# A change to a kernel

A Trainium2 kernel in Tile. Each change is traced through the code before it is run; then its result is given, and at the end why.

## The inputs

From the reference program:

~~~python
kernel_name = 'mk_adaln_d1_jaxref_r8_f4a0f6'
~~~

The reference program's inputs, by name, type and shape:

~~~text
L0_attn_x: float32 [2, 1024, 256]
L0_attn_Wq: float32 [256, 2048]
L0_attn_bq: float32 [2048]
L0_attn_Wk: float32 [256, 2048]
L0_attn_bk: float32 [2048]
L0_attn_Wv: float32 [256, 2048]
L0_attn_bv: float32 [2048]
L0_attn_Wo: float32 [2048, 256]
L0_attn_bo: float32 [256]
L0_ffn_wq_gate: int32 [704, 256]
L0_ffn_s_gate: float32 [704]
L0_ffn_wq_up: int32 [704, 256]
L0_ffn_s_up: float32 [704]
L0_ffn_wq_down: int32 [256, 704]
L0_ffn_s_down: float32 [256]
L0_c: float32 [2, 256]
L0_wmod: float32 [256, 1536]
~~~

## The kernel

This version passes the check below.

~~~python
from contextlib import ExitStack
import numpy as np
import concourse.bass as bass
import concourse.tile as tile
from concourse import mybir
from concourse.bass import ts
from concourse.masks import make_identity
from concourse._compat import with_exitstack
F32 = mybir.dt.float32
I32 = mybir.dt.int32
AF = mybir.ActivationFunctionType
ALU = mybir.AluOpType
PSUM = bass.MemoryType.PSUM
P = 128
B, S, D = 2, 1024, 256
H, DH = 16, 128
HID = 704
NT = S // P
KC = D // P
HG = 2
NG = H // HG
NF = (HID + P - 1) // P
FULL = (HID // P) * P
QB = 512
NB = S // QB
EPS = 1e-5
ZERO_POINT = 128.0
SCALE = DH ** -0.5
MASKED = -1e37
FLT_MAX = float(np.finfo(np.float32).max)
@with_exitstack
def adaln_block(ctx: ExitStack, tc: tile.TileContext, a, cos_d, sin_d, out):
    nc = tc.nc
    pool = lambda name, bufs, **k: ctx.enter_context(tc.tile_pool(name=name, bufs=bufs, **k))
    const = pool("const", 1)
    small = pool("small", 6)
    xnp = pool("xn", 4)
    fpool = pool("f", 2)
    rot = pool("rot", 2)
    ps_a = pool("ps_a", 2, space=PSUM)
    ps_o = pool("ps_o", 1, space=PSUM)
    ps_y = pool("ps_y", 1, space=PSUM)
    ps_sc = pool("ps_sc", 2, space=PSUM)
    x = [const.tile([P, NT, D], F32, name=f"x{b}") for b in range(B)]
    x_d = a["L0_attn_x"]
    R_BQ, R_BK, R_BV = 0, H, 2 * H
    cols = const.tile([P, 3 * H], F32, name="cols")
    sc = const.tile([P, B, KC], F32, name="sc")
    wmod = fpool.tile([P, 2, KC, 2 * D], F32, tag="f", name="wmod")
    wga = fpool.tile([P, KC, 2 * D], F32, tag="f", name="wga")
    def load_x(b, t, n, eng):
        eng.dma_start(x[b][:, t : t + n, :], x_d[b, :, t : t + n, :])
    nc.scalar.dma_start(sc, a["L0_c"])
    for n in range(KC):
        load_x(0, 2 * n, 2, nc.sync)
        half = slice(n * D, (n + 1) * D)
        nc.sync.dma_start(wmod[:, 0, :, half], a["L0_wmod"][0, :, :, half])
    nc.scalar.dma_start(cols, a["biases"])
    ident = const.tile([P, P], F32, name="ident")
    make_identity(nc, ident)
    ones = const.tile([P, P], F32, name="ones")
    nc.gpsimd.memset(ones, 1.0)
    warm_ps = ps_sc.tile([P, S], F32, tag="sc", name="warm_ps")
    for n in range(12):
        nc.tensor.matmul(warm_ps[:, :P], ones, ones, start=True, stop=True)
    warm = const.tile([P, 1], F32, name="warm")
    nc.scalar.activation(warm, ones[:, :1], AF.Silu)
    eps_t = const.tile([P, 1], F32, name="eps_t")
    nc.gpsimd.memset(eps_t, EPS)
    mask = const.tile([P, NT, P], F32, name="mask")
    nc.gpsimd.memset(mask, 0.0)
    nc.gpsimd.affine_select(
        out=mask[:, NT - 1, :],
        in_=mask[:, NT - 1, :],
        compare_op=ALU.is_ge,
        fill=MASKED,
        base=0,
        pattern=[[-1, P]],
        channel_multiplier=1,
    )
    modT = const.tile([P, 4, KC, B], F32, name="modT")
    gate = {
        (n, b): const.tile([P, D], F32, name=f"g{n}{b}") for n in ("a", "b") for b in range(B)
    }
    bo_bc = const.tile([P, D], F32, name="bo_bc")
    bvacc = const.tile([P, D], F32, name="bvacc")
    def modulation(which, pool, tag):
        pm = pool.tile([P, 512], F32, tag=tag, name=f"pm{which}")
        for n in range(2):
            for f in range(KC):
                at = (n * KC + f) * B
                for k in range(KC):
                    nc.tensor.matmul(
                        pm[:, at : at + B],
                        wmod[:, which // 2, k, n * D + f * P : n * D + (f + 1) * P],
                        sc[:, :, k],
                        start=(k == 0),
                        stop=(k == KC - 1),
                    )
        for n in range(2):
            nc.vector.tensor_scalar(
                modT[:, which + n].rearrange("p f b -> p (f b)"),
                pm[:, n * KC * B : (n + 1) * KC * B],
                float(n),
                None,
                ALU.add,
            )
    dram = pool("dram", 1, space=bass.MemoryType.DRAM)
    grow_d = dram.tile([B, 2 * D], F32, name="grow_d")
    def gates():
        pg = ps_a.tile([P, 512], F32, tag="a", name="pg")
        for k in range(KC):
            nc.tensor.matmul(pg[:B], sc[:, :, k], wga[:, k, :], start=(k == 0), stop=(k == KC - 1))
        sgn = rot.tile([P, QB], F32, tag="r1", name="sgn")[:B]
        nc.vector.tensor_scalar(sgn, pg[:B], 0.0, 2.0, ALU.is_ge, ALU.mult)
        mag = rot.tile([P, QB], F32, tag="r1", name="mag")[:B]
        nc.vector.tensor_scalar(mag, pg[:B], -1.0, None, ALU.mult)
        nc.vector.scalar_tensor_tensor(mag, pg[:B], 0.25, mag, ALU.max, ALU.max)
        nc.vector.scalar_tensor_tensor(mag, sgn, -1.0, mag, ALU.add, ALU.mult)
        nc.scalar.dma_start(grow_d, mag)
        for b in range(B):
            for m, n in enumerate(("a", "b")):
                nc.scalar.dma_start(
                    gate[n, b], grow_d[b : b + 1, m * D : (m + 1) * D].to_broadcast([P, D])
                )
    hpool = pool("hT", 1)
    wpool = pool("w", 2)
    vpool = pool("v", 2)
    qkpool = pool("qk", 2)
    ppool = pool("p", 3)
    ptpool = pool("pT", 1)
    opool = pool("attnT", 2)
    cos_t = hpool.tile([P, S], F32, tag="cs0", name="cos_t")
    sin_t = hpool.tile([P, S], F32, tag="cs1", name="sin_t")
    stats = {}
    def ln_stats(b, name, t):
        if t == 0:
            stats[b, name] = (
                small.tile([P, NT, 2], F32, tag="mv", name=f"mv_{name}{b}", bufs=2),
                small.tile([P, NT], F32, tag="rstd", name=f"rstd_{name}{b}", bufs=2),
            )
        st = small.tile([P, 6], F32, tag="st", name=f"st_{name}{b}_{t}")
        nc.vector.bn_stats(st, x[b][:, t, :])
        nc.vector.bn_aggr(stats[b, name][0][:, t, :], st)
    def ln_sqrt(b, name, t0, t1):
        mv, rstd = stats[b, name]
        nc.scalar.activation(rstd[:, t0:t1], mv[:, t0:t1, 1], AF.Sqrt, bias=eps_t)
    xns = {}
    def ln_scale(b, name, blk, part=range(4)):
        mv, rstd = stats[b, name]
        part = [4 * blk + j for j in part]
        some = slice(part[0], part[-1] + 1)
        nc.vector.reciprocal(rstd[:, some], rstd[:, some])
        for t in part:
            xn = xnp.tile([P, D], F32, tag="xn", name=f"xn_{name}{b}_{t}")
            nc.vector.tensor_scalar(
                xn, x[b][:, t, :], mv[:, t, 0:1], rstd[:, t : t + 1], ALU.subtract, ALU.mult
            )
            xns[b, name, t] = xn
    def ln_turn(b, name, blk, which, dest, split=False):
        for f in range(KC):
            pt = ps_a.tile([P, 512], F32, tag="a", name=f"ptx_{name}{b}_{blk}_{f}")
            for j in range(4):
                nc.tensor.transpose(
                    pt[:, ts(j, P)], xns[b, name, 4 * blk + j][:, ts(f, P)], ident
                )
            shift, scale = (modT[:, which + n, f, b : b + 1] for n in range(2))
            if split and f:
                nc.scalar.activation(dest[:, f, :], pt, AF.Identity, bias=shift, scale=scale)
            else:
                nc.vector.tensor_scalar(dest[:, f, :], pt, scale, shift, ALU.mult, ALU.add)
    wT = {
        n: const.tile([P, KC, w], F32, name=f"w{n}T")
        for n, w in (("gate", FULL), ("up", FULL), ("last", P))
    }
    wdT = [const.tile([P, NF, D], F32, name=f"wdT{b}") for b in range(B)]
    raws, sbc = {}, {}
    def ffn_scale_load():
        t = fpool.tile([P, 2 * HID], F32, tag="f", name="s_bc")
        nc.scalar.dma_start(t, a["scales"][:, : 2 * HID].to_broadcast([P, 2 * HID]))
        sbc.update(gate=t[:, :FULL], up=t[:, FULL : 2 * FULL], last=t[:, 2 * FULL :])
    def ffn_weight_load(n):
        if n == "gate":
            t = fpool.tile([P, KC * 2 * HID], I32, tag="f", name="raw")
            at = 0
            for m, w in (("gate", FULL), ("up", FULL), ("last", P)):
                raws[m] = t[:, at : at + KC * w].rearrange("p (k h) -> p k h", k=KC)
                at += KC * w
        nc.scalar.dma_start(raws[n], a[f"wq_{n}"])
    def ffn_weight_scale(n, k):
        nc.vector.scalar_tensor_tensor(
            wT[n][:, k, :], raws[n][:, k, :], -ZERO_POINT, sbc[n], ALU.add, ALU.mult
        )
    def ffn_down_load():
        raws["down"] = fpool.tile([P, NF, D], I32, tag="f", name="raw_down")
        nc.scalar.dma_start(raws["down"], a["wq_down"])
        sbc["down"] = xnp.tile([P, D], F32, tag="xn", name="s_down")
        nc.scalar.dma_start(sbc["down"], a["scales"][:, 2 * HID :].to_broadcast([P, D]))
    def ffn_down_scale(b, c):
        if c == 0:
            sd = sbc["down", b] = xnp.tile([P, D], F32, tag="xn", name=f"sd{b}")
            nc.vector.tensor_tensor(sd, sbc["down"], gate["b", b], ALU.mult)
        nc.vector.scalar_tensor_tensor(
            wdT[b][:, c : c + 2, :],
            raws["down"][:, c : c + 2, :],
            -ZERO_POINT,
            sbc["down", b].unsqueeze(1).to_broadcast([P, 2, D]),
            ALU.add,
            ALU.mult,
        )
    hT = {}
    def new_hT(b, blk):
        hT[b, blk] = hpool.tile([P, KC, QB], F32, tag=f"hT{blk}", name=f"hT{b}_{blk}")
        return hT[b, blk]
    def load_w(b, g, n):
        t = wpool.tile([P, KC, HG * DH], F32, tag=f"w{n}", name=f"w{n}_{b}{g}")
        nc.sync.dma_start(
            t, a[f"L0_attn_W{n}"][g]
        )
        weights[b, g][n] = t
    def load_proj(b, g):
        weights[b, g] = {}
        for n in ("q", "k", "v"):
            load_w(b, g, n)
    def load_out(b, g):
        t = wpool.tile([P, HG, D], F32, tag="wo", name=f"wo_{b}{g}")
        nc.sync.dma_start(
            t, a["L0_attn_Wo"][g]
        )
        if b == 0:
            for h in range(HG):
                c = R_BV + g * HG + h
                bw = small.tile([P, D], F32, tag="bw", name=f"bw_{g}{h}", bufs=2)
                nc.gpsimd.tensor_scalar(bw, t[:, h, :], cols[:, c : c + 1], None, ALU.mult)
                nc.gpsimd.tensor_tensor(bvacc, bvacc, bw, ALU.add)
        for h in range(HG):
            nc.gpsimd.tensor_tensor(t[:, h, :], t[:, h, :], gate["a", b], ALU.mult)
        weights[b, g]["o"] = t
    gbo = {}
    def bias_row():
        pb = ps_a.tile([P, 512], F32, tag="a", name="pbias")
        nc.tensor.matmul(pb[:, :D], ones, bvacc, start=True, stop=True)
        nc.vector.tensor_tensor(bo_bc, pb[:, :D], bo_bc, ALU.add)
        for b in range(B):
            gbo[b] = const.tile([P, D], F32, name=f"gbo{b}")
            nc.gpsimd.tensor_tensor(gbo[b], gate["a", b], bo_bc, ALU.mult)
    def add_bias(b, t):
        nc.gpsimd.tensor_tensor(x[b][:, t, :], x[b][:, t, :], gbo[b], ALU.add)
    vs, qks, outs, dens, rdens, probs, pTs = {}, {}, {}, {}, {}, {}, {}
    weights = {}
    def project_v(b, g, t):
        if t == 0:
            vs[b, g] = vpool.tile([P, NT, HG * DH], F32, tag="v", name=f"v_{b}{g}")
        pv = ps_a.tile([P, 512], F32, tag="a", name=f"pv_{b}{g}{t}")
        for j in range(2):
            n, r = divmod(t + j, QB // P)
            for k in range(KC):
                nc.tensor.matmul(
                    pv[:, ts(j, HG * DH)],
                    hT[b, n][:, k, ts(r, P)],
                    weights[b, g]["v"][:, k, :],
                    start=(k == 0),
                    stop=(k == KC - 1),
                )
        nc.scalar.copy(vs[b, g][:, t : t + 2, :].rearrange("p t d -> p (t d)"), pv)
    def project_qk(u, s, n):
        b, g, h = u
        head = g * HG + h
        if n == 0:
            qks[u, s] = qkpool.tile([P, S], F32, tag=f"{s}T", name=f"{s}T_{b}{g}{h}")
        dst = qks[u, s]
        pq = ps_a.tile([P, 512], F32, tag="a", name=f"p{s}_{b}{g}{h}{n}")
        for k in range(KC):
            nc.tensor.matmul(
                pq,
                weights[b, g][s][:, k, ts(h, DH)],
                hT[b, n][:, k, :],
                start=(k == 0),
                stop=(k == KC - 1),
            )
        c = (R_BQ if s == "q" else R_BK) + head
        sl, half = ts(n, QB), DH // 2
        r1 = rot.tile([P, QB], F32, tag="r1", name=f"r1_{s}{b}{g}{h}{n}")
        for to, of in ((slice(0, half), slice(half, DH)), (slice(half, DH), slice(0, half))):
            nc.scalar.activation(r1[to], pq[of], AF.Identity, bias=cols[of, c : c + 1])
        nc.gpsimd.tensor_tensor(r1, r1, sin_t[:, sl], ALU.mult)
        def rest():
            nc.vector.scalar_tensor_tensor(
                dst[:, sl], pq, cols[:, c : c + 1], cos_t[:, sl], ALU.add, ALU.mult
            )
            nc.gpsimd.tensor_tensor(dst[:, sl], dst[:, sl], r1, ALU.add)
        held.append(rest)
    held = []
    def release():
        for rest in held:
            rest()
        held.clear()
    def score(u, i):
        b, g, h = u
        tag = f"{b}{g}{h}{i}"
        qT, kT = qks[u, "q"], qks[u, "k"]
        L = (i + 1) * P
        if i == 0:
            dens[u] = small.tile([P, NT], F32, tag="den", name=f"den_{tag}", bufs=3)
            rdens[u] = small.tile([P, NT], F32, tag="rden", name=f"rden_{tag}", bufs=3)
        ps = ps_sc.tile([P, S], F32, tag="sc", name=f"ps_{tag}")
        for c in range(0, L, 512):
            e = min(L, c + 512)
            nc.tensor.matmul(ps[:, c:e], qT[:, ts(i, P)], kT[:, c:e], start=True, stop=True)
        nmax = small.tile([P, 1], F32, tag="nmax", name=f"nmax_{tag}")
        nc.vector.tensor_tensor_reduce(
            ps[:, :L],
            ps[:, :L],
            mask[:, NT - 1 - i :, :].rearrange("p t k -> p (t k)"),
            -SCALE,
            FLT_MAX,
            ALU.add,
            ALU.min,
            nmax,
        )
        return ps, nmax
    def expo(u, i, ps, nmax):
        b, g, h = u
        tag = f"{b}{g}{h}{i}"
        L = (i + 1) * P
        p = ppool.tile([P, S], F32, tag="p", name=f"p_{tag}")
        nc.scalar.activation(
            p[:, :L], ps[:, :L], AF.Exp, bias=nmax, scale=-1.0, accum_out=dens[u][:, i : i + 1]
        )
        probs[u, i] = p
    t32 = [const.tile([P, 4, 4, 4 * (j + 1), 32], F32, name=f"t32_{j}") for j in range(NB)]
    def turned(u, i):
        b, g, h = u
        blk, j = divmod(i, 4)
        p = probs.pop((u, i))
        nc.vector.transpose(
            t32[blk][:, :, j, : i + 1, :].rearrange("p c k b -> p k c b"),
            p[:, : (i + 1) * P].rearrange("p (k c a) -> p k c a", c=4, a=32),
        )
        if j < 3:
            return
        pT = ptpool.tile(
            [P, 4, 4, 4 * (blk + 1), 32], F32, tag=f"pT{blk}", name=f"pT_{b}{g}{h}{blk}"
        )
        pTs[u, blk] = pT
        for c in range(4):
            for r in range(4):
                nc.sync.dma_start(pT[ts(c, 32), r], t32[blk][ts(r, 32), c])
    pos = {}
    def values(u, blk, k0, k1):
        b, g, h = u
        if blk == 0 and k0 == 0:
            outs[u] = opool.tile([P, S], F32, tag="o", name=f"o_{b}{g}{h}")
        if k0 == 0:
            pos[u, blk] = ps_o.tile([P, 512], F32, tag="o", name=f"po_{b}{g}{h}{blk}")
        po = pos[u, blk]
        last = 4 * blk + 3
        pT = pTs[u, blk].rearrange("p r i k b -> p i r k b")
        for k in range(k0, k1):
            off = max(0, k - 4 * blk)
            nc.tensor.matmul(
                po[:, off * P :],
                vs[b, g][:, k, ts(h, DH)],
                pT[:, off:, :, k, :],
                start=(k == 0),
                stop=(k == last),
            )
        if k1 == last + 1:
            nc.scalar.copy(outs[u][:, ts(blk, QB)], po)
    banks = [(ps_y, "y"), (ps_o, "o"), (ps_a, "a"), (ps_a, "a")]
    turn = [0]
    def bank(name):
        pool, tag = banks[turn[0] % 4]
        turn[0] += 1
        return pool.tile([P, 512], F32, tag=tag, name=name)
    def project_out(u, t, late=False):
        b, g, h = u
        if t % 4 == 0:
            nc.vector.reciprocal(rdens[u][:, t : t + 4], dens[u][:, t : t + 4])
        name = f"py_{b}{g}{h}{t}"
        py = bank(name) if late else ps_y.tile([P, 512], F32, tag="y", name=name)
        nc.tensor.matmul(
            py[:, :D], outs[u][:, ts(t, P)], weights[b, g]["o"][:, h, :], start=True, stop=True
        )
        nc.vector.scalar_tensor_tensor(
            x[b][:, t, :], py[:, :D], rdens[u][:, t : t + 1], x[b][:, t, :], ALU.mult, ALU.add
        )
    h2s, gTs = {}, {}
    def new_h2(b, blk):
        tag = (f"hT{blk}", f"cs{blk}")[b]
        h2s[b, blk] = hpool.tile([P, KC, QB], F32, tag=tag, name=f"h2_{b}{blk}")
        return h2s[b, blk]
    def hidden(b, blk, c, late=True):
        if c == 0:
            gTs[b, blk] = fpool.tile([P, NF, QB], F32, tag="f", name=f"gT_{b}{blk}")
        last = c == NF - 1
        if late:
            pg = ps_sc.tile([P, S], F32, tag="sc", name=f"pgu_{b}{blk}{c}")
            pgs = [pg[:, ts(j, QB)] for j in range(2)]
        else:
            pgs = [
                ps_a.tile([P, 512], F32, tag="a", name=f"pgu_{b}{blk}{c}{j}") for j in range(2 - last)
            ]
        for pg, n in zip(pgs, ("gate",) if last else ("gate", "up")):
            for k in range(KC):
                nc.tensor.matmul(
                    pg,
                    wT["last"][:, k, :] if last else wT[n][:, k, ts(c, P)],
                    h2s[b, blk][:, k, :],
                    start=(k == 0),
                    stop=(k == KC - 1),
                )
        sg = ppool.tile([P, QB], F32, tag="p", name=f"sg_{b}{blk}{c}")
        if last:
            m = HID - FULL
            nc.scalar.activation(sg[m:], pgs[0][:m], AF.Silu)
            nc.vector.tensor_tensor(gTs[b, blk][:m, c, :], sg[m:], pgs[0][m:], ALU.mult)
        else:
            nc.scalar.activation(sg, pgs[0], AF.Silu)
            nc.vector.tensor_tensor(gTs[b, blk][:, c, :], sg, pgs[1], ALU.mult)
    def down(b, blk, j):
        t = blk * 4 + j
        pd = bank(f"pd_{b}{t}")
        for c in range(NF):
            m = min(P, HID - c * P)
            nc.tensor.matmul(
                pd[:, :D],
                gTs[b, blk][:m, c, ts(j, P)],
                wdT[b][:m, c, :],
                start=(c == 0),
                stop=(c == NF - 1),
            )
        yo = rot.tile([P, D], F32, tag="r1", name=f"yo_{b}{t}")
        nc.vector.tensor_tensor(yo, pd[:, :D], x[b][:, t, :], ALU.add)
        nc.sync.dma_start(out[b, ts(t, P), :], yo)
    units = [(b, g, h) for b in range(B) for g in range(NG) for h in range(HG)]
    N = len(units)
    def extras(n, i):
        if n == 0 and i == 2:
            gates()
        if n == 0 and i == 4:
            load_out(0, 0)
        if n == 0 and i == 6:
            modulation(2, ps_a, "a")
        if n == 2 and i == 7:
            ffn_scale_load()
        for m, name in ((3, "gate"), (5, "up"), (6, "last")):
            if n == m and i == 7:
                ffn_weight_load(name)
            if n == m + 1 and i in (2, 5):
                ffn_weight_scale(name, i // 4)
        if n in (4, 8) and i == 7:
            for t in range(4):
                load_x(1, n - 4 + t, 1, nc.scalar)
        if n == 10 and i == 7:
            ffn_down_load()
        if n in (11, 12) and i in (1, 3, 5):
            ffn_down_scale(n - 11, i - 1)
        if n == 13:
            ln_stats(1, "a", i)
        if n == 14 and i == 1:
            ln_sqrt(1, "a", 0, NT)
        for m, b, name in ((14, 1, "a"), (30, 0, "b")):
            if n == m and 2 <= i < 6:
                ln_scale(b, name, 0, (i - 2,))
            if n == m and i in (6, 7):
                if i == 6:
                    dest = new_hT(1, 0) if b else new_h2(0, 0)
                    ln_turn(b, name, 0, 0 if b else 2, dest)
                ln_scale(b, name, 1, ((0, 1), (2, 3))[i - 6])
            if n == m + 1 and i == 0:
                dest = new_hT(1, 1) if b else new_h2(0, 1)
                ln_turn(b, name, 1, 0 if b else 2, dest)
        if n == 14 and i == 5:
            bias_row()
        if n == 15:
            add_bias(0, i)
        if n == 20:
            add_bias(1, i)
        if n == 28:
            ln_stats(0, "b", i)
        if n == 29 and i == 1:
            ln_sqrt(0, "b", 0, NT)
    with tc.manual_schedule():
        nc.scalar.activation(
            sc.rearrange("p b k -> p (b k)"), sc.rearrange("p b k -> p (b k)"), AF.Silu
        )
        nc.scalar.activation(warm, eps_t, AF.Sqrt)
        weights[0, 0] = {}
        load_w(0, 0, "q")
        load_w(0, 0, "k")
        for t, t_d in ((cos_t, cos_d), (sin_t, sin_d)):
            nc.sync.dma_start(t[:, :QB], t_d[:, :QB])
        load_w(0, 0, "v")
        for t in (4, 6):
            load_x(0, t, 2, nc.sync)
        for t, t_d in ((cos_t, cos_d), (sin_t, sin_d)):
            nc.sync.dma_start(t[:, QB:], t_d[:, QB:])
        nc.sync.dma_start(wga, a["w_gates"])
        nc.sync.dma_start(wmod[:, 1], a["L0_wmod"][1])
        load_proj(*units[2][:2])
        nc.gpsimd.memset(bvacc, 0.0)
        for blk, t in enumerate(t32):
            for j in range(3):
                nc.gpsimd.memset(t[:, :, j, 4 * blk + j + 1 :, :], 0.0)
        for t in (0, 2):
            for j in range(2):
                ln_stats(0, "a", t + j)
            ln_sqrt(0, "a", t, t + 2)
            if t:
                ln_scale(0, "a", 0, (0, 1))
        modulation(0, ps_y, "y")
        ln_scale(0, "a", 0, (2, 3))
        ln_turn(0, "a", 0, 0, new_hT(0, 0), split=True)
        for s in ("q", "k"):
            project_qk(units[0], s, 0)
        for t in range(4, NT):
            ln_stats(0, "a", t)
        ln_sqrt(0, "a", 4, NT)
        for t in (0, 2):
            project_v(0, 0, t)
        held.pop(0)()
        ln_scale(0, "a", 1)
        held.pop(0)()
        ln_turn(0, "a", 1, 0, new_hT(0, 1), split=True)
        for s in ("q", "k"):
            project_qk(units[0], s, 1)
        nc.gpsimd.dma_start(bo_bc, a["L0_attn_bo"].to_broadcast([P, D]))
        for n, u in enumerate(units):
            b, g, h = u
            prev = units[n - 1] if n else None
            nxt = units[n + 1] if n + 1 < N else None
            nb, ng = (b, g + 1) if g + 1 < NG else (b + 1, 0)
            more = nb < B
            for i in range(NT):
                ps, nmax = score(u, i)
                if i >= 1:
                    turned(u, i - 1)
                elif prev:
                    turned(prev, NT - 1)
                expo(u, i, ps, nmax)
                if i < 4 and n > 1:
                    project_out(units[n - 2], 4 + i)
                if i >= 4 and prev:
                    project_out(prev, i - 4)
                release()
                if i in (1, 3, 4, 6) and nxt:
                    project_qk(nxt, *{1: ("q", 0), 3: ("k", 0), 4: ("q", 1), 6: ("k", 1)}[i])
                if i in (5, 6) and prev:
                    values(prev, 1, 4 * (i - 5), 4 * (i - 4))
                if i == 7 and prev:
                    values(u, 0, 0, 4)
                if n == 1 and i == 1:
                    values(prev, 0, 0, 4)
                if i in (0, 2):
                    if h == 0:
                        project_v(b, g, 4 + i)
                    elif more:
                        project_v(nb, ng, i)
                if not nxt and 1 <= i < 7:
                    hidden(0, 0, i - 1, late=False)
                extras(n, i)
                if i == 7 and h == 1:
                    if more:
                        load_out(nb, ng)
                    if n + 3 < N:
                        load_proj(*units[n + 3][:2])
        u, prev = units[-1], units[-2]
        turned(u, 7)
        for c in range(4):
            hidden(0, 1, c)
            project_out(prev, 4 + c, late=True)
            project_out(u, c, late=True)
        values(u, 1, 0, 8)
        hidden(0, 1, 4)
        for t in range(4, NT):
            project_out(u, t, late=True)
        hidden(0, 1, 5)
        for t in range(NT):
            ln_stats(1, "b", t)
        ln_sqrt(1, "b", 0, NT)
        down(0, 0, 0)
        ln_scale(1, "b", 0)
        down(0, 0, 1)
        down(0, 0, 2)
        ln_turn(1, "b", 0, 2, new_h2(1, 0))
        down(0, 0, 3)
        ln_scale(1, "b", 1)
        for c in range(NF):
            hidden(1, 0, c)
            if c == 0:
                ln_turn(1, "b", 1, 2, new_h2(1, 1))
            if c in (1, 2, 3, 4):
                down(0, 1, c - 1)
        for c in range(NF):
            hidden(1, 1, c)
            if c in (1, 2, 3, 4):
                down(1, 0, c - 1)
        for j in range(4):
            down(1, 1, j)
def _rotary_tables():
    f = np.float32
    inv = f(1.0) / f(10000.0) ** (np.arange(0, DH, 2, dtype=f) / f(DH))
    pos = np.outer(np.arange(S, dtype=f), inv).T
    cos, sin = np.cos(pos), np.sin(pos)
    return (
        np.ascontiguousarray(np.concatenate([cos, cos]).astype(f)),
        np.ascontiguousarray(np.concatenate([-sin, sin]).astype(f)),
    )
def kernel(**inputs):
    import concourse.bacc as bacc
    from concourse.bass_utils import run_bass_kernel_spmd
    nc = bacc.Bacc(
        "TRN2", target_bir_lowering=False, num_devices=1, dynamic_dma_scratch_size=4096
    )
    arrays, args = {}, {}
    def given(name, v):
        v = np.ascontiguousarray(v)
        arrays[name] = v
        return nc.dram_tensor(name, v.shape, mybir.dt.from_np(v.dtype), kind="ExternalInput").ap()
    v = {n: np.asarray(w) for n, w in inputs.items()}
    def by_partition(w, lead=0):
        n = w.shape[:lead]
        return np.moveaxis(w.reshape(*n, -1, P, w.shape[-1]), lead, lead + 1)
    args["L0_attn_x"] = given("in_x", by_partition(v["L0_attn_x"], 1))
    for n in "qkv":
        w = np.moveaxis(v[f"L0_attn_W{n}"].reshape(D, NG, HG * DH), 1, 0)
        args[f"L0_attn_W{n}"] = given(f"in_W{n}", by_partition(w, 1))
    args["L0_attn_Wo"] = given("in_Wo", by_partition(v["L0_attn_Wo"].reshape(NG, HG * DH, D), 1))
    biases = np.stack([v[f"L0_attn_b{n}"] for n in "qkv"]).reshape(3 * H, DH)
    args["biases"] = given("in_biases", biases.T)
    args["L0_attn_bo"] = given("in_bo", v["L0_attn_bo"].reshape(1, D))
    args["L0_c"] = given("in_c", np.moveaxis(v["L0_c"].reshape(B, KC, P), 2, 0))
    wmod = v["L0_wmod"].reshape(D, 2, 3, D)
    args["L0_wmod"] = given(
        "in_wmod", by_partition(np.moveaxis(wmod[:, :, :2], 1, 0).reshape(2, D, 2 * D), 1)
    )
    args["w_gates"] = given("in_w_gates", by_partition(wmod[:, :, 2].reshape(D, 2 * D)))
    gate, up, down = (v[f"L0_ffn_wq_{n}"].T for n in ("gate", "up", "down"))
    args["wq_gate"] = given("in_wq_gate", by_partition(gate[:, :FULL]))
    args["wq_up"] = given("in_wq_up", by_partition(up[:, :FULL]))
    args["wq_last"] = given(
        "in_wq_last", by_partition(np.concatenate([gate[:, FULL:], up[:, FULL:]], axis=1))
    )
    args["wq_down"] = given("in_wq_down", by_partition(np.concatenate([down, down[FULL:]])))
    sg, su, sd = (v[f"L0_ffn_s_{n}"] for n in ("gate", "up", "down"))
    args["scales"] = given(
        "in_scales", np.concatenate([sg[:FULL], su[:FULL], sg[FULL:], su[FULL:], sd])[None]
    )
    cos, sin = _rotary_tables()
    cos_d, sin_d = given("rotary_cos", cos), given("rotary_sin", sin)
    out = nc.dram_tensor("out_0", (B, S, D), F32, kind="ExternalOutput").ap()
    with tile.TileContext(nc) as tc:
        adaln_block(tc, args, cos_d, sin_d, out)
    r = run_bass_kernel_spmd(nc, [arrays], core_ids=[0])
    return r.results[0]["out_0"]
~~~

## The check

Each version is built for the chip and then run in the instruction-level simulator with its race detector on. The run must end, and the outputs must be finite and agree with the reference within bounds. A version can fail by a data race, a semaphore race, a deadlock, NaN or inf, wrong values, a read of memory that it has not written, or a refusal by the build. The simulator fills memory that was never written with NaN and refuses most reads of bytes that still belong to an earlier tile. Tile gives a tile its slot at its first write; tiles of one tag take their slots in the order in which the code first writes them, while other ready work may be reordered; a deadlock over slots is found when the kernel is built.

## Change 1, to the kernel above

~~~diff
--- before.py
+++ after.py
@@ -61,8 +61,10 @@
     ones = const.tile([P, P], F32, name="ones")
     nc.gpsimd.memset(ones, 1.0)
     warm_ps = ps_sc.tile([P, S], F32, tag="sc", name="warm_ps")
-    for n in range(12):
-        nc.tensor.matmul(warm_ps[:, :P], ones, ones, start=True, stop=True)
+    def warm_up(count):
+        for n in range(count):
+            nc.tensor.matmul(warm_ps[:, :P], ones, ones, start=True, stop=True)
+    warm_up(9)
     warm = const.tile([P, 1], F32, name="warm")
     nc.scalar.activation(warm, ones[:, :1], AF.Silu)
     eps_t = const.tile([P, 1], F32, name="eps_t")
@@ -97,6 +99,10 @@
                         start=(k == 0),
                         stop=(k == KC - 1),
                     )
+        pms[which] = pm
+    pms = {}
+    def shift_scale(which):
+        pm = pms[which]
         for n in range(2):
             nc.vector.tensor_scalar(
                 modT[:, which + n].rearrange("p f b -> p (f b)"),
@@ -111,16 +117,16 @@
         pg = ps_a.tile([P, 512], F32, tag="a", name="pg")
         for k in range(KC):
             nc.tensor.matmul(pg[:B], sc[:, :, k], wga[:, k, :], start=(k == 0), stop=(k == KC - 1))
-        sgn = rot.tile([P, QB], F32, tag="r1", name="sgn")[:B]
+        sgn = ppool.tile([P, S], F32, tag="p", name="sgn")[:B, :QB]
         nc.vector.tensor_scalar(sgn, pg[:B], 0.0, 2.0, ALU.is_ge, ALU.mult)
-        mag = rot.tile([P, QB], F32, tag="r1", name="mag")[:B]
+        mag = ppool.tile([P, S], F32, tag="p", name="mag")[:B, :QB]
         nc.vector.tensor_scalar(mag, pg[:B], -1.0, None, ALU.mult)
         nc.vector.scalar_tensor_tensor(mag, pg[:B], 0.25, mag, ALU.max, ALU.max)
         nc.vector.scalar_tensor_tensor(mag, sgn, -1.0, mag, ALU.add, ALU.mult)
-        nc.scalar.dma_start(grow_d, mag)
+        nc.sync.dma_start(grow_d, mag)
         for b in range(B):
             for m, n in enumerate(("a", "b")):
-                nc.scalar.dma_start(
+                nc.sync.dma_start(
                     gate[n, b], grow_d[b : b + 1, m * D : (m + 1) * D].to_broadcast([P, D])
                 )
     hpool = pool("hT", 1)
@@ -436,12 +442,11 @@
     units = [(b, g, h) for b in range(B) for g in range(NG) for h in range(HG)]
     N = len(units)
     def extras(n, i):
-        if n == 0 and i == 2:
-            gates()
         if n == 0 and i == 4:
             load_out(0, 0)
         if n == 0 and i == 6:
             modulation(2, ps_a, "a")
+            shift_scale(2)
         if n == 2 and i == 7:
             ffn_scale_load()
         for m, name in ((3, "gate"), (5, "up"), (6, "last")):
@@ -510,16 +515,20 @@
             if t:
                 ln_scale(0, "a", 0, (0, 1))
         modulation(0, ps_y, "y")
+        warm_up(3)
         ln_scale(0, "a", 0, (2, 3))
+        shift_scale(0)
         ln_turn(0, "a", 0, 0, new_hT(0, 0), split=True)
+        warm_up(5)
         for s in ("q", "k"):
             project_qk(units[0], s, 0)
         for t in range(4, NT):
             ln_stats(0, "a", t)
         ln_sqrt(0, "a", 4, NT)
+        held.pop(0)()
+        gates()
         for t in (0, 2):
             project_v(0, 0, t)
-        held.pop(0)()
         ln_scale(0, "a", 1)
         held.pop(0)()
         ln_turn(0, "a", 1, 0, new_hT(0, 1), split=True)
~~~

### Trace

1. The diff, hunk by hunk.
   - The warm-up loop becomes `warm_up(count)`. It is called with 9 here, still writing `warm_ps` (pool `ps_sc`, tag "sc", 2 bufs, two banks per tile).
   - `modulation` ends at `pms[which] = pm`. The two `tensor_scalar` writes of `modT` move into `shift_scale(which)`.
   - `gates`: `sgn` and `mag` move from `rot` "r1" (2 bufs) to `ppool` "p" (3 bufs, [128,1024] cut to `[:B, :QB]`). Five DMAs move from `nc.scalar` to `nc.sync`.
   - `extras`: `gates()` at n=0, i=2 is removed, and `shift_scale(2)` follows `modulation(2, ps_a, "a")`.
   - Prologue: `warm_up(3)`, `shift_scale(0)` and `warm_up(5)` are placed; `held.pop(0)()` and `gates()` now precede the two `project_v` calls.

2. Names. `gates` refers to `ppool`, which is assigned below it by `ppool = pool("p", 3)`. Is it bound at the call? `gates()` is called only inside `manual_schedule`, after that line, so the closure resolves. `pms = {}` is likewise executed before `modulation(0, ps_y, "y")`. `warm_up` captures `warm_ps` and `ones`, both created before it. All names are bound.

3. Late writes to `warm_ps`. Can its slot have passed to another tile before `warm_up(3)` or `warm_up(5)`? Tag "sc" is also first written by `score` and by the late form of `hidden`. The first `score` is in the unit loop, after both calls. So `warm_ps` holds slot 0 through 9+3+5 matmuls, `ps` of (0,0,0), i=0 takes slot 1, and i=1 takes the slot freed after the seventeenth matmul. Each matmul writes columns 0..127 with `start=True`, which the Trainium skill's PSUM page describes as clearing the written bits of the whole bank in the touched quadrants. No other accumulation group is open in that bank, because the live groups are in tiles of other pools, and live PSUM tiles do not share a bank. Nothing reads `warm_ps`. `ones` was memset before. This closes.

4. `pm` across its new gap. `modulation(0, ...)` fills columns 0..7 of the "y" tile: at = (n*2+f)*2 gives 0, 2, 4, 6, each with k=0 start and k=1 stop. A later start clears bits in the bank, but each earlier group has already stopped, so its data stay. Between this and `shift_scale(0)` stand `warm_up(3)` and `ln_scale(0, "a", 0, (2, 3))`, which allocate only "xn". Does another "y" tile come in between? The first is `project_out(prev, 0)` at n=1, i=4, far later. `shift_scale(0)` reads 0:4 and 4:8 and writes `modT[:, 0]` and `modT[:, 1]`.

5. `modT` before use. `ln_turn(0, "a", 0, 0, ...)` reads `modT[:, 0]` and `modT[:, 1]`, and it follows `shift_scale(0)`. `ln_scale` does not touch `modT`. For which=2, `shift_scale(2)` follows the matmuls directly, and the first reader is `ln_turn` at n=30. No read comes before its write.

6. `gates` inputs. `sc` after Silu is already consumed by `modulation(0)`. `wga` is loaded on sync by `nc.sync.dma_start(wga, a["w_gates"])`, printed before the call; PE merely waits there before `project_v`. The fpool "f" slots are `wmod` and `wga`; `s_bc` comes at n=2, after `modulation(2)` is done with `wmod` and `gates` with `wga`.

7. PSUM slots of "a" (2 bufs), the main suspicion for a cycle. Order: `ptx` f=0, `ptx` f=1, `pq` (q), `pq` (k), `pg`, `pv` t=0, `pv` t=2, then `ptx` of block 1. When `pg` is wanted, both slots are held by the two `pq` tiles.
   - `pq` (q) is freed by its two ACT reads and by the stt in the first `held.pop(0)()`, now placed just before `gates()`. That stt needs `pq`, `cols` and `cos_t`, and behind it in DVE order only `ln_stats` 4..7, whose x tiles are sync loads printed earlier.
   - So `pg` receives a slot; its DVE readers are the sgn, mag and max operations, after which it is free.
   - `pv` t=0 takes that slot, or the one of `pq` (k). If it must be the latter: the second pop is on DVE after `ln_scale(0, "a", 1)`, which needs `rstd` from `ln_sqrt(0, "a", 4, NT)`, put on ACT before the `pv` copies, and "xn" buffers whose transposes precede on PE. None of that needs `pv`.
   No cycle under either slot choice.

8. DVE order around `gates`: rest q, sgn, mag, max, stt, then `ln_scale`. The sgn operation waits for PE's `pg`. PE's `pg` waits for `wga`, `sc` and the slot freed by rest q, which stands earlier on DVE. No wait points at a later DVE instruction.

9. Tag "r1". With `sgn` and `mag` gone, the order is r1_q, r1_k, then the r1 tiles of block 1. r1_q is released by the GpSimd add of the first pop, and r1_k by the second pop. The pair for n=1 comes after both pops, so it is served. Had "r1" still carried `sgn` and `mag`, `mag` would have had to wait for r1_k, freed only by the second pop, which comes later on DVE; the move to "p" avoids that.

10. Tag "p" (3 bufs): `sgn`, `mag`, p at i=0, p at i=1. p at i=1 needs `sgn`'s slot, free after the last stt on DVE, or `mag`'s, free after the sync DMA to `grow_d`. Neither depends on p. The size [128,1024] matches the largest tile of the tag, so the space does not grow. Stale columns outside `[:B, :QB]` are not read: `expo` writes `p[:, :L]` and `turned` reads `p[:, : (i + 1) * P]`, the same extent.

11. Operands. `sgn` and `mag` begin at partition 0, so the stt with two SBUF inputs has one start quadrant. Each DVE operation has a single PSUM tensor input (`pg[:B]`). The source of the DRAM write is [2,512] and `grow_d` is [2,512].

12. The DMA queue move. Does the later load of `gate` read `grow_d` too early? The Trainium skill's DMA page says that the same queue does not order two DMAs and that a completion wait is required. `grow_d` is a tile of a DRAM pool, so Tile records the write-to-read dependency and emits that wait, independent of the issuing engine. Does sync stall into a cycle? Ahead of it are `wga`, `wmod[:, 1]` and `load_proj(0, 1)`, whose "w" slots are the second of two, free at that time. Behind it are `load_out` and the pT copies, on which `mag` does not depend. Both queues carry plain copies with no cast.

13. Consumers of `gate`: the first is `load_out(0, 0)` at n=0, i=4, on GpSimd, emitted after the moved `gates()`. Its `bvacc` was memset earlier. `bias_row` and `ffn_down_scale` are much later. The removed call in `extras` leaves no reader ahead of the writer.

14. The `held` list. The first pop still takes the q closure and the second the k closure; only the first moved, before `project_v`. The two block-1 closures remain for `release()` at n=0, i=0, and `score` at i=0..3 reads only columns under 512, written by the two pops.

15. Weighing. No dependency is reversed. The riskiest new access is `pg` taking an "a" slot in the prologue while both `pq` tiles are live; it is closed by `held.pop(0)()` standing immediately before `gates()`. The `modT` split closes on `shift_scale(0)` before `ln_turn`. The forecast is that the version passes, with a small residue for slot handling that the printed lines do not show.

Verdict before the run: it passes the check (chance of passing: 92 in 100).

### Result

The version passed the check.

## Why change 1 passed

A near version deadlocked:

~~~text
DeadlockException: Deadlock detected!
Tile pv_000_295 (needed by I-296, InstMatmult from kernel.py::264) is waiting for a slot of tag 'a' of pool 'ps_a' (bufs=2); all of that tag's slots are held by pg_280, pk_0000_258.
Tile mag_285 (needed by I-286, InstTensorScalarPtr from kernel.py::123) is waiting for a slot of tag 'r1' of pool 'rot' (bufs=2); all of that tag's slots are held by r1_k0000_261, sgn_283.
If the tiles on a line above must be live at the same time, raise bufs= for their tag or give some of them another tag.
  line 662, in kernel: with tile.TileContext(nc) as tc:
~~~

From that version to this one:

~~~diff
--- before.py
+++ after.py
@@ -118,7 +118,7 @@
         for k in range(KC):
             nc.tensor.matmul(pg[:B], sc[:, :, k], wga[:, k, :], start=(k == 0), stop=(k == KC - 1))
-        sgn = rot.tile([P, QB], F32, tag="r1", name="sgn")[:B]
+        sgn = ppool.tile([P, S], F32, tag="p", name="sgn")[:B, :QB]
         nc.vector.tensor_scalar(sgn, pg[:B], 0.0, 2.0, ALU.is_ge, ALU.mult)
-        mag = rot.tile([P, QB], F32, tag="r1", name="mag")[:B]
+        mag = ppool.tile([P, S], F32, tag="p", name="mag")[:B, :QB]
         nc.vector.tensor_scalar(mag, pg[:B], -1.0, None, ALU.mult)
         nc.vector.scalar_tensor_tensor(mag, pg[:B], 0.25, mag, ALU.max, ALU.max)
~~~

The place most likely to break is `gates()`, which moved from n=0, i=2 to between the two `held.pop(0)()` calls. There `r1_k` is still live: only the GpSimd add in the second pop releases it, and that pop's Vector work is issued after `gates()`. With "r1" at 2 bufs, one slot is `r1_k`. `sgn` would take the other and must live until the last `scalar_tensor_tensor`, so `mag` would need a third.

The near version's message shows this: `mag_285` waits for 'r1', held by `r1_k0000_261` and `sgn_283`. Without `mag`, `pg_280` is not finished with. `pk_0000_258` also needs the second pop, so `pv_000_295` waits on 'a'.

`ppool.tile([P, S], F32, tag="p", name="sgn")` and the matching `mag` line break the cycle: "p" has 3 bufs and no earlier tile. `pg` itself gets a slot because the first pop, now directly before `gates()`, frees the q tile of `ps_a`.

In the earlier kernel, `gates()` ran after `release()` at i=2 had emptied `held`, so "r1" there could drain without a later Vector instruction. The deciding rule, that a tile waits until a slot of its tag is free, comes from the code's `bufs` counts and the message.

The trace in hindsight. The trace reached the real cause. Step 9 decided it: it says `mag` "would have had to wait for r1_k, freed only by the second pop", which is what the near version's message names. Step 7 supplied the other half, the order of "a" tiles with `pg` following the first pop, and step 10 the three slots of "p". No conclusion of a step is false, but two wordings are: step 7 puts `ln_stats` 4..7 "behind" the first pop's stt, though they stand ahead of it in Vector order, and step 11 gives each operation a PSUM input, though the last `scalar_tensor_tensor` reads only `sgn` and `mag`. Recounted: 9+3+5 warm-up matmuls, columns 0, 2, 4, 6 in `pm`, and five DMAs moved to sync. Step 15 left a residue for slot handling; the clean build settles it for this order. What the chip does was not run.

To carry over. When a block that allocates tiles is moved between a deferred closure and the call that runs it, count for each tag the tiles that closure still holds against `bufs`, and, where `manual_schedule` fixes the order, check whether the release, or work that it depends on, is issued behind the waiting instruction on the same engine.
